# A change to a kernel

A Trainium2 kernel in Tile. Each change is traced through the code before it is run; then its result is given, and at the end why.

## The inputs

From the reference program:

~~~python
kernel_name = 'mk_recurrent_d2_jaxref_r8_1112e0'
~~~

The reference program's inputs, by name, type and shape:

~~~text
L0_attn_x: float32 [16, 256, 128]
L0_attn_W_qkv: float32 [384, 128]
L0_attn_W_out: float32 [128, 128]
L0_attn_b_out: float32 [128]
L0_ffn_gate_w: float32 [128, 8]
L0_ffn_w1: float32 [8, 128, 64]
L0_ffn_b1: float32 [8, 64]
L0_ffn_w2: float32 [8, 64, 128]
L0_ffn_b2: float32 [8, 128]
L1_attn_theta_K: float32 [128, 128]
L1_attn_theta_V: float32 [128, 128]
L1_attn_theta_Q: float32 [128, 128]
L1_attn_W0: float32 [128, 128]
L1_attn_b0: float32 [128]
L1_ffn_Wg: float32 [128, 8]
L1_ffn_W1: float32 [8, 128, 512]
L1_ffn_b1: float32 [8, 512]
L1_ffn_W2: float32 [8, 512, 128]
L1_ffn_b2: float32 [8, 128]
~~~

## The kernel

This version passes the check below. Lines that stand in the diff are not repeated here, as marked.

~~~python
from contextlib import ExitStack
import numpy as np
import concourse.bass as bass
import concourse.tile as tile
from concourse import mybir
from concourse.bass import ds, ts
from concourse.masks import make_identity
from concourse._compat import with_exitstack
from concourse.ap import dram_disjoint_views
from concourse.bass import IndirectOffsetOnAxis
F32 = mybir.dt.float32
BF16 = mybir.dt.bfloat16
I32 = mybir.dt.int32
AF = mybir.ActivationFunctionType
ALU = mybir.AluOpType
AX = mybir.AxisListType
PSUM = bass.MemoryType.PSUM
P = 128
E = 8
G = 8
# ... lines 21 to 27 stand in the diff
ROW = P + 2
PADS = 6
NFILL = 43
NROW = NFILL * PADS * P
assert NROW == (E * CAP + 1) * SLOT
NPAD = NS * SLOT
NRES = NPAD + 2 * NT * P
PIN = NT * 2
WROW = 2 * 4 * P + 4 + P
BATCH = 8
OFF = 1e30
LN_EPS = 1e-5
ATT_EPS = 1e-6
TOP_EPS = 1e-9
ETA = float(np.float32(0.01) * np.float32(2.0 / 128))
def _constants():
    s = np.arange(P)[:, None]
    t = np.arange(P)[None, :]
    out = [t // BLK < s // BLK, s <= t]
    sel = np.zeros((P, 4 * P), bool)
    for e in range(E):
        sel[e, e * 64:(e + 1) * 64] = True
# ... lines 50 to 55 stand in the diff
    ctx: ExitStack,
    tc: tile.TileContext,
    x, wqkvT, woutT, bout, gate0, w1_0, b1_0, w2_0, b2_0,
    thKT, thVT, thQT, W0T, b0, gate1, w1_1, b1_1, w2_1, b2_1, consts, out,
):
    nc = tc.nc
    wp = ctx.enter_context(tc.tile_pool(name="weights", bufs=1))
    keep = ctx.enter_context(tc.tile_pool(name="keep", bufs=1))
    p2 = ctx.enter_context(tc.tile_pool(name="p2", bufs=2))
    p3 = ctx.enter_context(tc.tile_pool(name="p3", bufs=3))
    ps_h = ctx.enter_context(tc.tile_pool(name="ps_h", bufs=3, space=PSUM))
    ps_y = ctx.enter_context(tc.tile_pool(name="ps_y", bufs=2, space=PSUM))
    ps_t = ctx.enter_context(tc.tile_pool(name="ps_t", bufs=3, space=PSUM))
    hbm = ctx.enter_context(tc.tile_pool(name="hbm", bufs=1, space=bass.MemoryType.DRAM))
    xs = x.rearrange("(g i p) d -> g p i d", p=P, i=4)
    outs = out.rearrange("(g i p) d -> g p i d", p=P, i=4)
    X = []
    for g in range(G):
        xt = keep.tile([P, 4, P], F32, tag=f"x{g}", name=f"x{g}")
        nc.sync.dma_start(out=xt, in_=xs[g])
        X.append(xt)
    def load(eng, shape, src, name):
        t = wp.tile(shape, F32, tag=name, name=name)
        eng.dma_start(out=t, in_=src)
        return t
    ident = wp.tile([P, P], F32, tag="ident", name="ident")
    make_identity(nc, ident)
    eps_t = wp.tile([P, 1], F32, tag="eps_t", name="eps_t")
    nc.gpsimd.memset(eps_t, LN_EPS)
    wqkv_sb = load(nc.scalar, [P, 3 * P], wqkvT, "wqkv_sb")
    wout_sb = load(nc.scalar, [P, P], woutT, "wout_sb")
    WKVG = wp.tile([P, 2 * P + E], F32, tag="WKVG", name="WKVG")
    nc.scalar.dma_start(out=WKVG[:, 0:P], in_=wqkvT[:, P:2 * P])
    nc.scalar.dma_start(out=WKVG[:, 2 * P:], in_=gate0)
    bout_bc = load(nc.scalar, [P, P], bout.partition_broadcast(P), "bout_bc")
    consts_sb = load(nc.scalar, [P, consts.shape[1]], consts, "consts_sb")
# ... lines 92 to 103 stand in the diff
    res = hbm.tile([NRES, P], F32, name="res")
    wv = wts.rearrange("(e p) w -> e p w", p=P)
    for e in range(E):
        nc.sync.dma_start(out=wv[e, :, 0:4 * P], in_=w1_1[e])
        nc.sync.dma_start(
            out=wv[e, :, 4 * P:8 * P].rearrange("f (c d) -> f c d", c=4),
            in_=w2_1[e].rearrange("(c f) d -> f c d", f=P),
        )
        nc.sync.dma_start(out=wv[e, :, 8 * P:8 * P + 4], in_=b1_1[:, ts(e, 4)])
        nc.sync.dma_start(out=wv[e, :, 8 * P + 4:], in_=b2_1[e].partition_broadcast(P))
    pad = p3.tile([P, PADS, ROW], F32, tag="xw", name="pad", bufs=3)
    nc.gpsimd.memset(pad, 0.0)
    rows_q = rows.rearrange("(q p j) w -> q p j w", q=NFILL, p=P)
    for q in range(NFILL):
        nc.sync.dma_start(out=rows_q[q], in_=pad)
    nc.sync.dma_start(out=res[ds(NRES - P, P), :], in_=pad[:, 0, 0:P])
    spare = keep.tile([P, NS, 2], I32, tag="spare", name="spare")
    nc.gpsimd.iota(spare, pattern=[[SLOT, NS], [P, 2]], base=0, channel_multiplier=1)
    to = keep.tile([P, NT, 2], I32, tag="to", name="to")
    nc.gpsimd.iota(to, pattern=[[2, NT], [1, 2]], base=NPAD, channel_multiplier=PIN)
    earlier = consts_sb[:, 0:P]
    upto = consts_sb[:, P:2 * P]
    sel_sb = consts_sb[0:E, ds(2 * P, 4 * P)]
    at = 6 * P
    falling = consts_sb[:, ds(at, E)].unsqueeze(2)
# ... lines 129 to 138 stand in the diff
    nc.scalar.copy(wvT, wvp)
# ... lines 140 to 149 stand in the diff
        nc.scalar.copy(thT, thp)
        wrp = ps_t.tile([P, P], F32, tag="t", name=f"wrp{j}")
        nc.tensor.matmul(wrp, lhsT=thT, rhs=W0_sb, start=True, stop=True)
        if j == 0:
# ... lines 154 to 170 stand in the diff
    def stats(g, mv):
        for i in range(4):
            st = p3.tile([P, 6], F32, tag="st", name=f"st{g}_{i}")
            nc.vector.bn_stats(st, X[g][:, i, :])
            nc.vector.bn_aggr(mv[:, i, :], st)
    def centre(mv, rstd, n):
        nb = p3.tile([P, n], F32, tag=f"nb{n}", name="nb")
        nc.vector.scalar_tensor_tensor(nb, mv[:, :, 0], -1.0, rstd, ALU.mult, ALU.mult)
        return nb
    def turned(layer, g, xn):
        tp = ps_t.tile([P, 4, P], F32, tag="t", name=f"tp{layer}_{g}")
        for i in range(4):
            nc.tensor.transpose(tp[:, i, :], xn[:, i, :], ident)
        xnT = keep.tile([P, 4, P], F32, tag=f"xnT{g}", name=f"xnT{layer}_{g}")
        nc.scalar.copy(xnT, tp)
        return xnT
    def norm0(g):
        mv = p3.tile([P, 4, 2], F32, tag="mv", name=f"mv0_{g}")
        stats(g, mv)
        rstd = p3.tile([P, 4], F32, tag="rstd", name=f"rstd0_{g}")
        nc.scalar.activation(rstd, mv[:, :, 1], AF.Sqrt, bias=eps_t)
        nc.vector.reciprocal(rstd, rstd)
        nb = centre(mv, rstd, 4)
        xn = p2.tile([P, 4, P], F32, tag="xn", name=f"xn0_{g}")
        for i in range(4):
            nc.scalar.activation(
                xn[:, i, :], X[g][:, i, :], AF.Identity, bias=nb[:, i:i + 1], scale=rstd[:, i:i + 1]
            )
        return turned(0, g, xn)
    def inverse_root(v, n):
        V = nc.vector
        a, y, h = (p3.tile([P, n], F32, tag=t, name=t) for t in ("ir_a", "ir_y", "ir_h"))
        i = p3.tile([P, n], I32, tag="ir_i", name="ir_i")
        V.tensor_scalar(a, v, LN_EPS, None, ALU.add)
        V.tensor_scalar(i, a.bitcast(I32), 1, None, ALU.logical_shift_right)
        V.tensor_scalar(h, a, -0.5, None, ALU.mult)
        V.tensor_scalar(y.bitcast(I32), i, -1.0, 1597463007.0, ALU.mult, ALU.add)
        for _ in range(3):
            V.tensor_tensor(a, y, y, ALU.mult)
# ... lines 210 to 216 stand in the diff
        rstd = inverse_root(mv[:, :, 1], BATCH)
        nb = centre(mv, rstd, BATCH)
        out = []
        for h in range(2):
            g = 2 * q + h
            XW[g] = p3.tile([P, 2, 4, ROW], F32, tag="xw", name=f"xw{g}", bufs=3)
            xn = XW[g][:, 0, :, 0:P]
            for i in range(4):
                j = 4 * h + i
                nc.scalar.activation(
                    xn[:, i, :], X[g][:, i, :], AF.Identity, bias=nb[:, j:j + 1], scale=rstd[:, j:j + 1]
                )
            xnT = turned(1, g, xn)
# ... lines 230 to 245 stand in the diff
            return p2.tile(shape, F32, tag=f"{what}{n}", name=f"{what}_{name}", bufs=2 if n == BATCH else 1)
        def over(ap):
            return ap.unsqueeze(1).to_broadcast(sh)
        def reduce(out, in_, op):
            nc.vector.tensor_reduce(out, in_.rearrange("p e i -> p i e"), AX.X, op)
        V = nc.vector
        D, V1, ex = (tl(x, sh) for x in ("d_d", "d_v", "d_ex"))
        O = tl("d_o", [P, 2, E, n])
        m, r = tl("d_m", [P, n]), tl("d_r", [P, n])
        fall = falling.to_broadcast(sh)
        reduce(m, L, ALU.max)
        V.tensor_tensor(D, L, over(m), ALU.subtract)
        nc.scalar.activation(ex, D, AF.Tanh, scale=0.5)
        V.scalar_tensor_tensor(V1, D, 0.0, fall, ALU.is_equal, ALU.mult)
        reduce(r, V1, ALU.max)
        V.tensor_tensor(O[:, 0], V1, over(r), ALU.is_equal)
        V.scalar_tensor_tensor(D, O[:, 0], -3.0e38, D, ALU.mult, ALU.min)
        reduce(m, D, ALU.max)
        V.tensor_tensor(V1, D, over(m), ALU.is_equal)
        V.tensor_tensor(V1, V1, fall, ALU.mult)
        reduce(r, V1, ALU.max)
        V.tensor_tensor(O[:, 1], V1, over(r), ALU.is_equal)
        V.tensor_scalar(D, ex, -1.0, 1.0, ALU.mult, ALU.add)
        V.reciprocal(D, D)
        V.scalar_tensor_tensor(ex, ex, 1.0, D, ALU.add, ALU.mult)
        return O, ex, V1, r, reduce, tl
    def gate0(half, L, mask, u):
# ... lines 273 to 289 stand in the diff
        V = nc.vector
        O, ex, V1, r, reduce, tl = two_best(L, n, f"d{q}")
        S, OV = tl("d_s", sh), tl("d_ov", sh2)
        V.tensor_tensor(S, O[:, 0], O[:, 1], ALU.add)
        SC = tl("d_sc", sh)
        V.tensor_tensor_scan(
            SC.rearrange("p e i -> p (e i)"), not_first, S.rearrange("p e i -> p (e i)"),
            0.0, ALU.mult, ALU.add,
        )
        V.tensor_tensor(V1, SC, S, ALU.subtract)
        cp = ps_t.tile([P, E * n + E], F32, tag="t", name=f"cp{q}")
        nc.tensor.matmul(cp[:, 0:E * n], lhsT=strict, rhs=S.rearrange("p e i -> p (e i)"), start=True, stop=False)
        nc.tensor.matmul(cp[:, 0:E * n], lhsT=ones_sq, rhs=V1.rearrange("p e i -> p (e i)"), start=False, stop=True)
        last = tl("d_last", [P, E])
        V.tensor_copy(last, SC[:, :, n - 1])
        nc.tensor.matmul(cp[:, E * n:], lhsT=ones_sq, rhs=last, start=True, stop=True)
        V.tensor_tensor(
            S, cp[:, 0:E * n].rearrange("p (e i) -> p e i", e=E), free.unsqueeze(2).to_broadcast(sh), ALU.add
        )
        V.tensor_tensor(free, free, cp[:, E * n:], ALU.add)
# ... lines 310 to 317 stand in the diff
        V.scalar_tensor_tensor(r, r, TOP_EPS, at[:, 0, :], ALU.mult, ALU.add)
        V.tensor_tensor(r, r, at[:, 1, :], ALU.add)
        V.reciprocal(r, r)
        for h in range(BATCH // 4):
            V.tensor_tensor(
# ... lines 323 to 335 stand in the diff
        V.tensor_tensor(nb, free[0:1], region[0:1], ALU.subtract)
        V.tensor_scalar(nb, nb, 1.0 / SLOT, (SLOT - 1) / (2.0 * SLOT), ALU.mult, ALU.add)
        V.tensor_scalar(nb, nb, 12582912.0, None, ALU.add)
        V.tensor_scalar(nb, nb, 12582912.0, None, ALU.subtract)
        ends = keep.tile([1, E], F32, tag="d_ends", name="d_ends")
        V.tensor_tensor_scan(ends, ones_sq[0:1, 0:E], nb, 0.0, ALU.mult, ALU.add)
        sh = [1, NS, E]
        le = keep.tile(sh, F32, tag="d_le", name="d_le")
        V.tensor_tensor(
            le, ends.unsqueeze(1).to_broadcast(sh), slot_no.unsqueeze(2).to_broadcast(sh), ALU.is_le
        )
        sx = keep.tile([1, NS], F32, tag="d_sx", name="d_sx")
        V.tensor_reduce(sx, le, AX.X, ALU.add)
        expert = keep.tile([1, NS], I32, tag="expert", name="expert")
        V.tensor_scalar(expert, sx, float(E - 1), None, ALU.min)
        V.tensor_tensor(le, le, nb.unsqueeze(1).to_broadcast(sh), ALU.mult)
        st = keep.tile([1, NS], F32, tag="d_st", name="d_st")
        V.tensor_reduce(st, le, AX.X, ALU.add)
        V.scalar_tensor_tensor(st, sx, float(CAP), st, ALU.mult, ALU.subtract)
        V.tensor_tensor(st, st, slot_no, ALU.add)
        where = keep.tile([1, NS], I32, tag="where", name="where")
        V.tensor_scalar(where, st, float(E * CAP), None, ALU.min)
        return expert, where
    def attention(g, xnT, logits):
        qp = ps_h.tile([P, 4, P], F32, tag="h", name=f"qp{g}")
        nc.tensor.matmul(qp, lhsT=wqkv_sb[:, 0:P], rhs=xnT, start=True, stop=True)
# ... lines 362 to 381 stand in the diff
            sp = ps_y.tile([P, 2, P + 1], F32, tag="y", name=f"sp{g}_{b}")
# ... lines 383 to 403 stand in the diff
            nc.tensor.matmul(
                hp, lhsT=w1_0sb[:, ts(q, 2), :].rearrange("p e h -> p (e h)"), rhs=xnT, start=True, stop=False
# ... lines 406 to 453 stand in the diff
                TB[0:m, 0:j + 1, j].unsqueeze(2).to_broadcast(sh), ALU.mult,
            )
            nc.vector.tensor_tensor(TB[0:m, 0:j + 1, j + 1:], TB[0:m, 0:j + 1, j + 1:], t, ALU.add)
            yield
# ... lines 458 to 479 stand in the diff
            a = ps_t.tile([P, 4, P], F32, tag="t", name=f"sa{b}" + n)
            nc.tensor.matmul(a[:, 0, :], lhsT=K[:, 2 * b, :], rhs=K[:, 2 * b + 1, :], start=True, stop=True)
            nc.tensor.matmul(a[:, 1:3, :], lhsT=K[:, 2 * b, :], rhs=Q[:, ts(b, 2), :], start=True, stop=True)
            nc.tensor.matmul(a[:, 3, :], lhsT=K[:, 2 * b + 1, :], rhs=Q[:, 2 * b + 1, :], start=True, stop=True)
            Sb = p2.tile([P, 4, P], F32, tag=("T", "TT")[b], name=f"S{b}" + n)
            nc.vector.scalar_tensor_tensor(Sb, a, 1.0, mKQ, ALU.add, ALU.mult)
            S.append(Sb)
            yield
        mp = ps_t.tile([P, 4, P], F32, tag="t", name="mp" + n)
        for j in range(4):
            nc.tensor.matmul(mp[:, j, :], lhsT=B[:, j, :], rhs=D[:, j, :], start=True, stop=True)
        MT = p2.tile([P, 4, P], F32, tag="U", name="MT" + n)
        nc.scalar.copy(MT, mp)
        yield
        EE = []
        for c in range(2):
            def two(name, lhs, rhs):
                p = ps_t.tile([P, 2, P], F32, tag="t", name=name + n)
                for b in range(2):
# ... lines 499 to 509 stand in the diff
            nc.scalar.copy(y, yp)
            yield
            e = y
            for k in range(NB - 1):
                p = two(f"e{c}{k}p", lambda b: MT[:, 2 * b + c, :], lambda b: e[:, b, :])
                en = p2.tile([P, 2, P], F32, tag=f"e{c}", name=f"e{c}{k}" + n)
                nc.vector.tensor_tensor(en, p, y, ALU.add)
                e = en
                yield
            EE.append(e)
        op = ps_t.tile([P, 4, P], F32, tag="t", name="op" + n)
        for b in range(2):
# ... lines 522 to 528 stand in the diff
    WT, XG, XT, HT = {}, {}, {}, {}
    def fetch(s, table):
        why = "the numbers are sums of comparisons and counts, capped"
        e, at = (
            nc.values_load(
                t[0:1, s:s + 1], engines=[mybir.EngineType.SP], min_val=0, max_val=top,
                skip_runtime_bounds_check_because=why,
            )
            for t, top in zip(table, (E - 1, E * CAP))
        )
        xg = p3.tile([P, 2, ROW], F32, tag="xg", name=f"xg{s}", bufs=4)
        nc.sync.dma_start(out=xg, in_=rows_s[ds(at, 1)].rearrange("o h p w -> p (o h) w"))
        wt = p3.tile([P, WROW], F32, tag="wt", name=f"wt{s}", bufs=4)
        nc.sync.dma_start(out=wt, in_=wv[ds(e, 1)].rearrange("o p w -> (o p) w"))
        XG[s], WT[s] = xg, wt
    def turn(s):
        xg = XG.pop(s)
        go = p3.tile([P, 2, 2], F32, tag="go", name=f"go{s}", bufs=6)
        nc.vector.tensor_copy(go[:, :, 0], xg[:, :, P])
        nc.vector.tensor_tensor(go[:, :, 1].bitcast(I32), xg[:, :, P + 1].bitcast(I32), spare[:, s, :], ALU.max)
        xp = ps_t.tile([P, 2, P], F32, tag="t", name=f"xp{s}")
        for h in range(2):
            nc.tensor.transpose(xp[:, h, :], xg[:, h, 0:P], ident)
        xgT = p2.tile([P, SLOT], F32, tag="xgT", name=f"xgT{s}")
        nc.vector.tensor_copy(xgT, xp.rearrange("p h t -> p (h t)"))
        XT[s] = xgT, go
    def hidden(s):
        wt, xgT = WT[s], XT[s][0]
        hT = p2.tile([P, 4, SLOT], F32, tag="hT", name=f"hT1_{s}")
        for c2 in range(2):
            hp = ps_h.tile([P, 2, SLOT], F32, tag="h", name=f"hp1_{s}_{c2}")
            for c in range(2):
                nc.tensor.matmul(hp[:, c], lhsT=wt[:, ts(2 * c2 + c, P)], rhs=xgT, start=True, stop=True)
            for c in range(2):
                j = 8 * P + 2 * c2 + c
                nc.scalar.activation(hT[:, 2 * c2 + c], hp[:, c], AF.Gelu, bias=wt[:, j:j + 1])
        HT[s] = hT
        return hT
    def result(s):
        wt, hT, go = WT.pop(s), HT.pop(s), XT.pop(s)[1]
        yp = ps_y.tile([P, 2, P], F32, tag="y", name=f"yp1_{s}")
        for h in range(2):
            for c in range(4):
                nc.tensor.matmul(
                    yp[:, h, :], lhsT=hT[:, c, ts(h, P)], rhs=wt[:, ds(4 * P + c * P, P)],
                    start=(c == 0), stop=(c == 3),
                )
        y = p3.tile([P, 2, P], F32, tag="y", name=f"y{s}")
        nc.vector.tensor_tensor(y, yp, rep(wt[:, 8 * P + 4:], 2), ALU.add)
        for h in range(2):
            nc.vector.tensor_scalar(y[:, h, :], y[:, h, :], go[:, h, 0:1], None, ALU.mult)
        for h in range(2):
            nc.gpsimd.indirect_dma_start(
                out=parts_y[2 * s + h],
                out_offset=IndirectOffsetOnAxis(ap=go[:, h, 1:2].bitcast(I32), axis=0),
                in_=y[:, h, :], in_offset=None,
            )
    res_by = res[ds(NPAD, P * PIN), :].rearrange("(p i) d -> p i d", p=P)
    def gathered(g):
        tag = ("xw", "wt", "wt", "xw", "wt", "wt", "xw", "hT")[g]
        pool, bufs = (p2, 2) if tag == "hT" else (p3, {"xw": 3, "wt": 4}[tag])
        t = pool.tile([P, 4, 2, P], F32, tag=tag, name=f"fk{g}", bufs=bufs)
        eng = (nc.sync, nc.scalar)[g % 2]
        eng.dma_start(out=t.rearrange("p i k d -> p (i k) d"), in_=res_by[:, ts(g, 8), :])
# ... lines 593 to 621 stand in the diff
    for g in range(G):
        mixture0(g, xnT0[g], s0[g], mask, u)
        if g >= 2 and g % 2 == 0:
# ... lines 625 to 633 stand in the diff
            for one in (a, b):
                next(one)
                yield
    def steps():
# ... lines 638 to 649 stand in the diff
    done = 0
    for s in range(NS):
        for half in range(2):
            if half == 0:
                if s + 3 < NS:
                    fetch(s + 3, table)
                if s + 1 < NS:
                    last = hidden(s + 1)
            else:
# ... lines 659 to 672 stand in the diff
    from concourse.bass_utils import run_bass_kernel_spmd as run
    a = {name: np.asarray(v) for name, v in inputs.items()}
    laid = {
        "x": a["L0_attn_x"].reshape(NT * P, P),
        "wqkvT": a["L0_attn_W_qkv"].T,
        "woutT": a["L0_attn_W_out"].T,
        "bout": a["L0_attn_b_out"],
        "gate0": a["L0_ffn_gate_w"],
        "w1_0": a["L0_ffn_w1"],
        "b1_0": a["L0_ffn_b1"].reshape(4, P).T,
        "w2_0": a["L0_ffn_w2"],
        "b2_0": a["L0_ffn_b2"],
        "thKT": a["L1_attn_theta_K"].T,
        "thVT": a["L1_attn_theta_V"].T,
        "thQT": a["L1_attn_theta_Q"].T,
        "W0T": a["L1_attn_W0"].T,
        "b0": a["L1_attn_b0"],
        "gate1": a["L1_ffn_Wg"],
        "w1_1": a["L1_ffn_W1"],
        "b1_1": a["L1_ffn_b1"].reshape(E * 4, P).T,
        "w2_1": a["L1_ffn_W2"],
        "b2_1": a["L1_ffn_b2"],
        "consts": _constants(),
    }
    nc = bacc.Bacc("TRN2", target_bir_lowering=False, num_devices=1)
    arrays, args = {}, []
    for name, v in laid.items():
        v = np.ascontiguousarray(v)
        arrays[f"in_{name}_dram"] = v
        args.append(nc.dram_tensor(f"in_{name}_dram", v.shape, mybir.dt.from_np(v.dtype), kind="ExternalInput").ap())
    args.append(nc.dram_tensor("out_0_dram", (NT * P, P), F32, kind="ExternalOutput").ap())
    with tile.TileContext(nc) as tc:
        tile_kernel(tc, *args)
    r = run(nc, [arrays], core_ids=[0])
    return r.results[0]["out_0_dram"].reshape(16, 256, P)
~~~

## The check

Each version is built for the chip and then run in the instruction-level simulator with its race detector on. The run must end, and the outputs must be finite and agree with the reference within bounds. A version can fail by a data race, a semaphore race, a deadlock, NaN or inf, wrong values, a read of memory that it has not written, or a refusal by the build. The simulator fills memory that was never written with NaN and refuses most reads of bytes that still belong to an earlier tile. Tile gives a tile its slot at its first write; tiles of one tag take their slots in the order in which the code first writes them, while other ready work may be reordered; a deadlock over slots is found when the kernel is built.

## Change 1, to the kernel above

~~~diff
--- before.py
+++ after.py
@@ -21,7 +21,7 @@
 NT = 32
 BLK = 32
 NB = P // BLK
-STEPS = 15
+STEPS = 14
 SLOT = 256
 NS = (2 * NT * P + E * (SLOT - 1)) // SLOT
 CAP = NT * P // SLOT
@@ -50,6 +50,7 @@
     out.append(sel)
     for row in (E - np.arange(E), np.arange(E * BATCH) % BATCH > 0, np.arange(NS), np.arange(E) * CAP * SLOT):
         out.append(np.broadcast_to(row[None, :], (P, row.size)))
+    out.append(np.concatenate([s // E == np.arange(3), s % E == 0], axis=1))
     return np.concatenate(out, axis=1).astype(np.float32)
 @with_exitstack
 def tile_kernel(
@@ -92,12 +93,14 @@
     w1_0sb = load(nc.gpsimd, [P, E, 64], w1_0.rearrange("e d h -> d e h"), "w1_0sb")
     w2_0sb = load(nc.gpsimd, [P, 4, P], w2_0.rearrange("(q two) h d -> (two h) q d", two=2), "w2_0sb")
     b1_0sb = load(nc.gpsimd, [P, 4], b1_0, "b1_0sb")
-    b2_0sb = load(nc.gpsimd, [E, P], b2_0, "b2_0sb")
+    bias3 = wp.tile([3 * E, 2 * P], F32, tag="bias3", name="bias3")
+    for k in range(3):
+        nc.gpsimd.dma_start(out=bias3[ts(k, E), 0:P], in_=b2_0)
     thK_sb = load(nc.gpsimd, [P, P], thKT, "thK_sb")
     thQ_sb = load(nc.gpsimd, [P, P], thQT, "thQ_sb")
     thV_sb = load(nc.gpsimd, [P, P], thVT, "thV_sb")
     W0_sb = load(nc.gpsimd, [P, P], W0T, "W0_sb")
-    b0_bc = load(nc.gpsimd, [P, P], b0.partition_broadcast(P), "b0_bc")
+    nc.gpsimd.dma_start(out=bias3[:, P:], in_=b0.partition_broadcast(3 * E))
     gate1_sb = load(nc.gpsimd, [P, E], gate1, "gate1_sb")
     wts = hbm.tile([E * P, WROW], F32, name="wts")
     rows = hbm.tile([NROW, ROW], F32, name="rows")
@@ -129,10 +132,43 @@
     not_first = consts_sb[:, ds(at + E, E * BATCH)]
     slot_no = consts_sb[0:1, ds(at + E + E * BATCH, NS)]
     region = consts_sb[:, ds(at + E + E * BATCH + NS, E)]
+    third = consts_sb[0:3 * E, ds(at + 2 * E + E * BATCH + NS, 4)]
     ones_sq = wp.tile([P, P], F32, tag="ones_sq", name="ones_sq")
     nc.gpsimd.memset(ones_sq, 1.0)
+    minus_eta = wp.tile([P, 1], F32, tag="minus_eta", name="minus_eta")
+    nc.gpsimd.memset(minus_eta, -ETA)
     strict = wp.tile([P, P], F32, tag="strict", name="strict")
-    nc.vector.tensor_tensor(strict, upto, ident, ALU.subtract)
+    sel_off = wp.tile([E, 4 * P], BF16, tag="sel_off", name="sel_off")
+    mKQ = wp.tile([P, 4, P], F32, tag="mKQ", name="mKQ")
+    nc.gpsimd.memset(mKQ, -ETA)
+    free = keep.tile([P, E], F32, tag="free", name="free")
+    B2 = wp.tile([3 * E, P], BF16, tag="B2", name="B2")
+    starts = wp.tile([3 * E, P], BF16, tag="starts", name="starts")
+    B0 = wp.tile([3 * E, 2 * P + E], BF16, tag="B0", name="B0")
+    def prepare():
+        n = 3 * E
+        hi, mid = (p2.tile([n, 2 * P], BF16, tag=t, name=f"third_{t}") for t in ("e0", "e1"))
+        a, acc = (p2.tile([n, 2 * P], F32, tag=t, name=f"third_{t}") for t in ("R2", "y"))
+        V = nc.gpsimd
+        V.tensor_copy(hi, bias3)
+        V.tensor_tensor(a, bias3, hi, ALU.subtract)
+        V.tensor_copy(mid, a)
+        V.tensor_tensor(a, a, mid, ALU.subtract)
+        V.tensor_scalar(acc, hi, third[:, 0:1], None, ALU.mult)
+        V.tensor_scalar(bias3, mid, third[:, 1:2], None, ALU.mult)
+        V.tensor_tensor(acc, acc, bias3, ALU.add)
+        V.tensor_scalar(a, a, third[:, 2:3], None, ALU.mult)
+        V.tensor_tensor(B2, acc[:, 0:P], a[:, 0:P], ALU.add)
+        V.memset(B0, 0.0)
+        for k in range(2):
+            V.tensor_tensor(B0[:, ts(k, P)], acc[:, P:], a[:, P:], ALU.add)
+        V.tensor_copy(starts, third[:, 3:4].to_broadcast([n, P]))
+        V = nc.vector
+        V.tensor_tensor(strict, upto, ident, ALU.subtract)
+        V.tensor_scalar(sel_off, sel_sb, OFF, None, ALU.mult)
+        for j in (1, 3):
+            V.tensor_scalar(mKQ[:, j, :], upto, -ETA, None, ALU.mult)
+        V.tensor_copy(free, region)
     wvp = ps_t.tile([P, P], F32, tag="t", name="wvp")
     nc.tensor.transpose(wvp, wqkv_sb[:, 2 * P:], ident)
     wvT = p2.tile([P, P], F32, tag="kvs", name="wvT")
@@ -140,10 +176,8 @@
     wvo = ps_t.tile([P, P], F32, tag="t", name="wvo")
     nc.tensor.matmul(wvo, lhsT=wvT, rhs=wout_sb, start=True, stop=True)
     nc.vector.tensor_copy(WKVG[:, P:2 * P], wvo)
-    sel_off = wp.tile([E, 4 * P], BF16, tag="sel_off", name="sel_off")
-    nc.vector.tensor_scalar(sel_off, sel_sb, OFF, None, ALU.mult)
     WRO = wp.tile([P, 2 * P + E], F32, tag="WRO", name="WRO")
-    for j, th in enumerate((thK_sb, thQ_sb)):
+    def merged(j, th):
         thp = ps_t.tile([P, P], F32, tag="t", name=f"thp{j}")
         nc.tensor.transpose(thp, th, ident)
         thT = p2.tile([P, P], F32, tag="kvs", name=f"thT{j}")
@@ -154,17 +188,11 @@
             nc.vector.tensor_tensor(WRO[:, 0:P], wrp, thV_sb, ALU.subtract)
         else:
             nc.vector.tensor_copy(WRO[:, P:2 * P], wrp)
-    nc.vector.tensor_copy(WRO[:, 2 * P:], gate1_sb)
-    mKK = wp.tile([P, P], F32, tag="mKK", name="mKK")
-    nc.vector.tensor_scalar(mKK, earlier, -ETA, None, ALU.mult)
-    mKQ = wp.tile([P, 4, P], F32, tag="mKQ", name="mKQ")
-    nc.gpsimd.memset(mKQ, -ETA)
-    for j in (1, 3):
-        nc.vector.tensor_scalar(mKQ[:, j, :], upto, -ETA, None, ALU.mult)
+            nc.vector.tensor_copy(WRO[:, 2 * P:], gate1_sb)
     DT = [keep.tile([P, 4, P], F32, tag=f"DT{j}", name=f"DT{j}") for j in range(3)]
     for j in range(3):
         nc.gpsimd.memset(DT[j], 0.0)
-    blk_in = hbm.tile([P, NT, BLK], F32, name="blk_in")
+    kk_hbm = hbm.tile([P, NT, P], F32, name="kk_hbm")
     blk_out = hbm.tile([NT * NB, BLK, BLK], F32, name="blk_out")
     def rep(ap, n):
         return ap.unsqueeze(1).to_broadcast([ap.shape[0], n, ap.shape[1]])
@@ -210,7 +238,7 @@
             V.tensor_tensor(a, a, h, ALU.mult)
             V.scalar_tensor_tensor(y, a, 1.5, y, ALU.add, ALU.mult)
         return y
-    def norm1(q, logits):
+    def norm1(q):
         mv = p3.tile([P, BATCH, 2], F32, tag="mv1", name=f"mv1_{q}")
         for h in range(2):
             stats(2 * q + h, mv[:, ts(h, 4), :])
@@ -230,16 +258,15 @@
             nc.gpsimd.tensor_copy(XW[g][:, 1, :, 0:P], xn)
             for k in range(2):
                 nc.gpsimd.tensor_copy(XW[g][:, k, :, ROW - 1].bitcast(I32), to[:, ts(g, 4), k])
-            RO = keep.tile([P, 4, 2, P], F32, tag=f"RO{g}", name=f"RO{g}")
+            if h == 0:
+                RO = keep.tile([P, BATCH, 2 * P + E], F32, tag=f"RO{q}", name=f"RO{q}")
             for i in range(4):
                 rp = ps_h.tile([P, 2 * P + E], F32, tag="h", name=f"rp{g}_{i}")
-                nc.tensor.matmul(rp, lhsT=xnT[:, i, :], rhs=WRO, start=True, stop=True)
-                nc.vector.tensor_copy(logits[:, :, 4 * h + i], rp[:, 2 * P:])
-                nc.vector.tensor_tensor(
-                    RO[:, i], rp[:, 0:2 * P].rearrange("p (k d) -> p k d", k=2), rep(b0_bc, 2), ALU.add
-                )
-            out.append((xnT, RO))
-        return out
+                nc.tensor.matmul(rp, lhsT=xnT[:, i, :], rhs=WRO, start=True, stop=False)
+                nc.tensor.matmul(rp, lhsT=starts, rhs=B0, start=False, stop=True)
+                nc.scalar.copy(RO[:, 4 * h + i, :], rp)
+            out.append((xnT, RO[:, ts(h, 4), :]))
+        return out, RO[:, :, 2 * P:].rearrange("p i e -> p e i")
     def two_best(L, n, name):
         sh = [P, E, n]
         def tl(what, shape):
@@ -273,17 +300,17 @@
         n = NT // 2
         V = nc.vector
         O, ex, V1, r, reduce, tl = two_best(L, n, f"g{half}")
-        mk = mask[:, ts(half, n), :].rearrange("p i e -> p e i")
+        mk = mask[:, ts(half, n), 0:E].rearrange("p i e -> p e i")
         V.tensor_tensor(mk, O[:, 0], O[:, 1], ALU.add)
         V.tensor_tensor(V1, ex, mk, ALU.mult)
+        for k in (1, 2):
+            nc.gpsimd.tensor_copy(mask[:, ts(half, n), ts(k, E)], mask[:, ts(half, n), 0:E])
         reduce(r, ex, ALU.add)
         V.reciprocal(r, r)
         uh = u[:, ts(half, n)]
         reduce(uh, V1, ALU.add)
         V.scalar_tensor_tensor(uh, uh, 0.5, r, ALU.mult, ALU.mult)
     parts_r = dram_disjoint_views(rows, 2 * NT)
-    free = keep.tile([P, E], F32, tag="free", name="free")
-    nc.vector.tensor_copy(free, region)
     def dispatch(q, L):
         n = BATCH
         sh, sh2 = [P, E, n], [P, 2, E, n]
@@ -310,8 +337,8 @@
         V.tensor_tensor(OV, O, S.unsqueeze(1).to_broadcast(sh2), ALU.mult)
         at = tl("d_at", [P, 2, n])
         V.tensor_reduce(at, OV.rearrange("p k e i -> p k i e"), AX.X, ALU.add)
-        place = p2.tile([P, 2, n], I32, tag="d_place", name=f"place{q}")
-        V.tensor_copy(place, at)
+        places = tl("d_places", [P, 2, n])
+        V.tensor_copy(places, at)
         reduce(r, ex, ALU.add)
         V.tensor_tensor(OV, O, ex.unsqueeze(1).to_broadcast(sh2), ALU.mult)
         V.tensor_reduce(at, OV.rearrange("p k e i -> p k i e"), AX.X, ALU.add)
@@ -323,13 +350,16 @@
                 XW[2 * q + h][:, :, :, P], at[:, :, ts(h, 4)],
                 r[:, ts(h, 4)].unsqueeze(1).to_broadcast([P, 2, 4]), ALU.mult,
             )
-        for i in range(BATCH):
+        def send(i, convert):
+            place = p2.tile([P, 2], I32, tag="d_place", name=f"place{q}_{i}", bufs=4)
+            tc.keep_in_program_order(convert(place, places[:, :, i]))
             for k in range(2):
                 nc.gpsimd.indirect_dma_start(
                     out=parts_r[2 * (BATCH * q + i) + k],
-                    out_offset=IndirectOffsetOnAxis(ap=place[:, k, i:i + 1], axis=0),
+                    out_offset=IndirectOffsetOnAxis(ap=place[:, k:k + 1], axis=0),
                     in_=XW[2 * q + i // 4][:, k, i % 4, :], in_offset=None,
                 )
+        sends.extend((send, i) for i in range(BATCH))
     def slot_table():
         V = nc.vector
         nb = keep.tile([1, E], F32, tag="d_nb", name="d_nb")
@@ -362,20 +392,22 @@
         qT = p2.tile([P, 4, P], F32, tag="U", name=f"qT{g}")
         nc.vector.tensor_scalar(qT, qp, 0.0, ATT_EPS, ALU.max, ALU.add)
         k = p2.tile([P, 4, P], F32, tag="T", name=f"k{g}")
-        v = p2.tile([P, 4, P + 1], F32, tag="TT", name=f"v{g}")
-        nc.gpsimd.memset(v[:, :, P:], 1.0)
+        v = p2.tile([P, 4, 1 + P + E], F32, tag="TT", name=f"v{g}")
+        nc.gpsimd.memset(v[:, :, 0:1], 1.0)
         for i in range(4):
             kvp = ps_h.tile([P, 2 * P + E], F32, tag="h", name=f"kvp{g}_{i}")
             nc.tensor.matmul(kvp, lhsT=xnT[:, i, :], rhs=WKVG, start=True, stop=True)
             nc.vector.tensor_scalar(k[:, i, :], kvp[:, 0:P], 0.0, ATT_EPS, ALU.max, ALU.add)
-            nc.scalar.copy(v[:, i, 0:P], kvp[:, P:2 * P])
-            nc.vector.tensor_copy(logits[:, :, 4 * (g % 4) + i], kvp[:, 2 * P:])
-        s = keep.tile([P, 4, 2, P], F32, tag=f"RO{g}", name=f"s0_{g}")[:, :, 0, :]
+            nc.scalar.copy(v[:, i, 1:], kvp[:, P:])
+        nc.gpsimd.tensor_copy(logits[:, :, ts(g % 4, 4)], v[:, :, 1 + P:].rearrange("p i e -> p e i"))
+        if g % 2 == 0:
+            S0[g // 2] = keep.tile([P, BATCH, 2 * P + E], F32, tag=f"RO{g // 2}", name=f"s0_{g}")
+        s = S0[g // 2][:, ts(g % 2, 4), 0:P]
         kw = ps_t.tile([P, 2, P + 1], F32, tag="t", name=f"kw{g}")
         for b in range(2):
             for c in range(2):
                 j = 2 * b + c
-                nc.tensor.matmul(kw[:, b, :], lhsT=k[:, j, :], rhs=v[:, j, :], start=(c == 0), stop=(c == 1))
+                nc.tensor.matmul(kw[:, b, :], lhsT=k[:, j, :], rhs=v[:, j, 0:P + 1], start=(c == 0), stop=(c == 1))
         kws = p2.tile([P, 2, P + 1], F32, tag="kws", name=f"kws{g}")
         nc.scalar.copy(kws, kw)
         for b in range(2):
@@ -383,21 +415,21 @@
             for c in range(2):
                 nc.tensor.matmul(sp[:, c, :], lhsT=qT[:, 2 * b + c, :], rhs=kws[:, b, :], start=True, stop=True)
             z = p3.tile([P, 2], F32, tag="z", name=f"z{g}_{b}")
-            nc.vector.tensor_scalar(z, sp[:, :, P], ATT_EPS, None, ALU.add)
+            nc.vector.tensor_scalar(z, sp[:, :, 0], ATT_EPS, None, ALU.add)
             nc.vector.reciprocal(z, z)
             for c in range(2):
                 nc.vector.scalar_tensor_tensor(
-                    s[:, 2 * b + c, :], sp[:, c, 0:P], z[:, c:c + 1], bout_bc, ALU.mult, ALU.add
+                    s[:, 2 * b + c, :], sp[:, c, 1:], z[:, c:c + 1], bout_bc, ALU.mult, ALU.add
                 )
         return s
     def mixture0(g, xnT, s, mask, u):
-        mp = ps_t.tile([E, 4, P], F32, tag="t", name=f"mp0_{g}")
+        mp = ps_t.tile([3 * E, 4, P], F32, tag="t", name=f"mp0_{g}")
         for i in range(4):
             nc.tensor.transpose(mp[:, i, :], mask[:, 4 * g + i, :], ident)
-        mT = p2.tile([E, 4, P], F32, tag="mT", name=f"mT{g}")
+        off = p2.tile([E, 4, P], BF16, tag="off", name=f"off{g}")
+        nc.scalar.activation(off, mp[0:E], AF.Copy, bias=-1.0)
+        mT = p2.tile([3 * E, 4, P], BF16, tag="mT", name=f"mT{g}")
         nc.scalar.copy(mT, mp)
-        off = p2.tile([E, 4, P], BF16, tag="off", name=f"off{g}")
-        nc.scalar.activation(off, mp, AF.Copy, bias=-1.0)
         hT2 = [p2.tile([P, 2, 4, P], F32, tag="hT", name=f"hT0_{g}_{h}") for h in range(2)]
         for q in range(4):
             hp = ps_h.tile([P, 4, P], F32, tag="h", name=f"hp0_{g}_{q}")
@@ -406,48 +438,54 @@
             )
             nc.tensor.matmul(hp, lhsT=sel_off[:, ts(q, P)], rhs=off, start=False, stop=True)
             nc.scalar.activation(hT2[q // 2][:, q % 2], hp, AF.Gelu, bias=b1_0sb[:, q:q + 1])
+            if sends:
+                send, i = sends.pop(0)
+                send(i, nc.scalar.copy)
         yp = ps_y.tile([P, 4, P], F32, tag="y", name=f"yp0_{g}")
         for i in range(4):
             for q in range(4):
                 nc.tensor.matmul(yp[:, i, :], lhsT=hT2[q // 2][:, q % 2, i, :], rhs=w2_0sb[:, q, :], start=(q == 0), stop=False)
-            nc.tensor.matmul(yp[:, i, :], lhsT=mT[:, i, :], rhs=b2_0sb, start=False, stop=True)
-        t = p2.tile([P, 4, P], F32, tag="U", name=f"t0_{g}")
-        a = p2.tile([P, 4, P], F32, tag="T", name=f"a0_{g}")
+            nc.tensor.matmul(yp[:, i, :], lhsT=mT[:, i, :], rhs=B2, start=False, stop=True)
+        f = p2.tile([P, 4, P], F32, tag="U", name=f"f0_{g}")
+        t = p2.tile([P, 4, P], F32, tag="T", name=f"t0_{g}")
         for i in range(4):
-            ui = u[:, 4 * g + i:4 * g + i + 1]
-            nc.scalar.activation(t[:, i, :], yp[:, i, :], AF.Tanh, scale=ui)
-            nc.vector.scalar_tensor_tensor(a[:, i, :], yp[:, i, :], ui, s[:, i, :], ALU.mult, ALU.mult)
-        nc.vector.scalar_tensor_tensor(a, t, 1.0, a, ALU.add, ALU.mult)
-        nc.vector.tensor_tensor(X[g], X[g], a, ALU.add)
+            nc.scalar.activation(f[:, i, :], yp[:, i, :], AF.Copy, scale=u[:, 4 * g + i:4 * g + i + 1])
+        nc.scalar.activation(t, f, AF.Tanh)
+        nc.vector.scalar_tensor_tensor(f, t, 1.0, f, ALU.add, ALU.mult)
+        nc.vector.tensor_tensor(f, f, s, ALU.mult)
+        nc.vector.tensor_tensor(X[g], X[g], f, ALU.add)
     def keys(g, xnT):
         n = f"_{g}"
         pp = ps_t.tile([P, 4, P], F32, tag="t", name="projk" + n)
         nc.tensor.matmul(pp, lhsT=thK_sb, rhs=xnT, start=True, stop=True)
         K = keep.tile([P, 4, P], F32, tag=f"K{g}", name="K" + n)
         nc.scalar.copy(K, pp)
+        qp = ps_t.tile([P, 4, P], F32, tag="t", name="projq" + n)
+        nc.tensor.matmul(qp, lhsT=thQ_sb, rhs=xnT, start=True, stop=True)
+        nc.scalar.copy(xnT, qp)
         kk = ps_t.tile([P, 4, P], F32, tag="t", name="kk" + n)
         for i in range(4):
             nc.tensor.matmul(kk[:, i, :], lhsT=K[:, i, :], rhs=K[:, i, :], start=True, stop=True)
-        cb = p2.tile([P, 4, BLK], F32, tag="cb", name="cb" + n)
-        for i in range(NB):
-            q = ts(i, BLK)
-            nc.vector.tensor_scalar(cb[q], kk[q, :, q], 1.0, -ETA, ALU.add, ALU.mult)
-        nc.sync.dma_start(out=blk_in[:, ts(g, 4), :], in_=cb)
+        cb = p2.tile([P, 4, P], F32, tag="TT", name="cb" + n)
+        nc.scalar.activation(cb, kk, AF.Identity, bias=minus_eta, scale=-ETA)
+        nc.sync.dma_start(out=kk_hbm[:, ts(g, 4), :], in_=cb)
         return K
     NH = NT // 2
     def invert_blocks(half):
         m = NB * NH
-        NBK = p2.tile([P, BLK, BLK], F32, tag="hT", name=f"NBK{half}")
-        src = blk_in.rearrange("(i s) c t -> c i s t", i=NB)
+        NBK, TB = (
+            p3.tile([P, BLK, BLK], F32, tag=("wt", "xw")[half], name=f"{t}{half}", bufs=(4, 3)[half])
+            for t in ("NBK", "TB")
+        )
+        src = kk_hbm.rearrange("(i c) s t -> i s c t", i=NB)
         for i in range(NB):
-            nc.sync.dma_start(out=NBK[i * NH:(i + 1) * NH], in_=src[ts(half, NH), i])
-        TB = p2.tile([P, BLK, BLK], F32, tag="hT", name=f"TB{half}")
+            nc.sync.dma_start(out=NBK[i * NH:(i + 1) * NH], in_=src[i, ts(half, NH), :, ts(i, BLK)])
         nc.vector.memset(TB[0:m], 0.0)
         nc.vector.memset(TB[0:m].rearrange("p c r -> p (c r)")[:, ::BLK + 1], 1.0)
         for j in range(BLK - 1):
             n = BLK - 1 - j
             sh = [m, j + 1, n]
-            tmp = p2.tile([P, (BLK // 2) ** 2], F32, tag="tmp", name=f"inv{half}_{j}")
+            tmp = p2.tile([P, (BLK // 2) ** 2], F32, tag="tmp", name=f"inv{half}_{j}", bufs=1)
             t = tmp[0:m, 0:(j + 1) * n].rearrange("p (c r) -> p c r", r=n)
             nc.vector.tensor_tensor(
                 t, NBK[0:m, j, j + 1:].unsqueeze(1).to_broadcast(sh),
@@ -458,22 +496,16 @@
         nc.sync.dma_start(out=blk_out[ts(half, m)], in_=TB[0:m])
         yield
     blk_by = blk_out.rearrange("(h i c) s r -> h i s c r", h=2, i=NB)
-    def solve(g, xnT, K, RO):
+    def solve(g, Q, K, RO):
         n = f"_{g}"
+        R, O = RO[:, :, 0:P], RO[:, :, P:2 * P]
         D = DT[g % 3]
         for i in range(NB):
             q = ts(i, BLK)
             nc.sync.dma_start(out=D[q, :, q], in_=blk_by[g // 4, i, :, ts(g % 4, 4), :])
-        qp = ps_t.tile([P, 4, P], F32, tag="t", name="projq" + n)
-        nc.tensor.matmul(qp, lhsT=thQ_sb, rhs=xnT, start=True, stop=True)
-        Q = p2.tile([P, 4, P], F32, tag="fk0", name="Q" + n)
-        nc.scalar.copy(Q, qp)
-        yield
-        kk = ps_t.tile([P, 4, P], F32, tag="t", name="kk2" + n)
-        for i in range(4):
-            nc.tensor.matmul(kk[:, i, :], lhsT=K[:, i, :], rhs=K[:, i, :], start=True, stop=True)
         B = p2.tile([P, 4, P], F32, tag="xn", name="B" + n)
-        nc.vector.scalar_tensor_tensor(B, kk, 1.0, rep(mKK, 4), ALU.add, ALU.mult)
+        nc.sync.dma_start(out=B, in_=kk_hbm[:, ts(g, 4), :])
+        nc.vector.tensor_tensor(B, B, rep(earlier, 4), ALU.mult)
         yield
         S = []
         for b in range(2):
@@ -499,11 +531,11 @@
                     nc.tensor.matmul(p[:, b, :], lhsT=lhs(b), rhs=rhs(b), start=True, stop=True)
                 return p
             if c == 0:
-                r = RO[:, 0:4:2, 0, :]
+                r = R[:, 0:4:2, :]
             else:
                 rp = two("r2p", lambda b: S[b][:, 0, :], lambda b: EE[0][:, b, :])
                 r = p2.tile([P, 2, P], F32, tag="R2", name="R2" + n)
-                nc.vector.tensor_tensor(r, rp, RO[:, 1:4:2, 0, :], ALU.add)
+                nc.vector.tensor_tensor(r, rp, R[:, 1:4:2, :], ALU.add)
                 yield
             yp = two(f"y{c}p", lambda b: D[:, 2 * b + c, :], lambda b: r[:, b, :])
             y = p2.tile([P, 2, P], F32, tag="y", name=f"y{c}" + n)
@@ -522,7 +554,7 @@
             nc.tensor.matmul(op[:, 2 * b, :], lhsT=S[b][:, 1, :], rhs=EE[0][:, b, :], start=True, stop=True)
             nc.tensor.matmul(op[:, 2 * b + 1, :], lhsT=S[b][:, 2, :], rhs=EE[0][:, b, :], start=True, stop=False)
             nc.tensor.matmul(op[:, 2 * b + 1, :], lhsT=S[b][:, 3, :], rhs=EE[1][:, b, :], start=False, stop=True)
-        nc.vector.tensor_tensor(RO[:, :, 1, :], op, RO[:, :, 1, :], ALU.add)
+        nc.vector.tensor_tensor(O, op, O, ALU.add)
         yield
     parts_y = dram_disjoint_views(res, 2 * NS)
     rows_s = rows.rearrange("(b h p) w -> b h p w", h=2, p=P)
@@ -593,29 +625,32 @@
         return t
     def last_add(g, s, both):
         f = p2.tile([P, 4, P], F32, tag=("U", "xn")[g % 2], name=f"f{g}")
-        eng = (nc.vector, nc.gpsimd)[g % 2]
-        eng.tensor_tensor(f, both[:, :, 0, :], both[:, :, 1, :], ALU.add)
+        nc.vector.tensor_tensor(f, both[:, :, 0, :], both[:, :, 1, :], ALU.add)
         nc.scalar.activation(f, f, AF.Silu)
         nc.vector.tensor_tensor(f, f, s, ALU.mult)
         nc.vector.tensor_tensor(X[g], X[g], f, ALU.add)
     def some(work, n):
         for _ in range(n):
             next(work, None)
-    mask = keep.tile([P, NT, E], F32, tag="mask", name="mask")
+    mask = keep.tile([P, NT, 3 * E], F32, tag="mask", name="mask")
     u = keep.tile([P, NT], F32, tag="u", name="u")
-    xnT0, s0 = [], []
+    xnT0, s0, S0, sends = [], [], {}, []
     for g in range(G):
         if g % 4 == 0:
             logits0 = p2.tile([P, E, NT // 2], F32, tag="logits0", name=f"logits0_{g}")
         xnT0.append(norm0(g))
         s0.append(attention(g, xnT0[g], logits0))
+        if g == 1:
+            prepare()
         if g % 4 == 3:
             gate0(g // 4, logits0, mask, u)
+    for j, th in enumerate((thK_sb, thQ_sb)):
+        merged(j, th)
     XW, first, K1, blocks = {}, [], [], []
     def second(q):
-        logits1 = p2.tile([P, E, BATCH], F32, tag="logits1", name=f"logits1_{q}")
-        first.extend(norm1(q, logits1))
-        dispatch(q, logits1)
+        pair, logits = norm1(q)
+        first.extend(pair)
+        dispatch(q, logits)
         K1.extend(keys(g, first[g][0]) for g in (2 * q, 2 * q + 1))
         if q % 2:
             blocks.append(invert_blocks(q // 2))
@@ -625,9 +660,11 @@
             second(g // 2 - 1)
         if blocks:
             some(blocks[0], 10)
+    some(blocks[0], BLK)
+    while sends:
+        send, i = sends.pop(0)
+        send(i, nc.scalar.copy)
     second(G // 2 - 1)
-    some(blocks[0], BLK)
-    table = slot_table()
     def both(g):
         a, b = (solve(j, first[j][0], K1[j], first[j][1]) for j in (g, g + 1))
         for _ in range(STEPS):
@@ -638,12 +675,14 @@
         for g in range(0, G, 2):
             yield from both(g)
     work = steps()
+    for n in range(2 * STEPS):
+        some(work, 1)
+        if sends:
+            send, i = sends.pop(0)
+            send(i, nc.vector.tensor_copy)
+    table = slot_table()
     for s in range(3):
         fetch(s, table)
-    for _ in range(STEPS):
-        some(work, 2)
-        some(blocks[1], 2)
-    some(blocks[1], BLK)
     turn(0)
     hidden(0)
     turn(1)
@@ -659,14 +698,16 @@
                 if s + 2 < NS:
                     turn(s + 2)
                 result(s)
-            due = min(6 * STEPS, (2 * s + half + 1) * 6 * STEPS // (2 * NS - 6))
+            some(blocks[1], 2)
+            due = (2 * s + half + 1) * 6 * STEPS // (2 * NS + 2)
             some(work, due - done)
             done = due
+    some(work, 6 * STEPS - done)
     warm = p3.tile([P, 1], F32, tag="warm", name="warm", bufs=1)
     nc.scalar.activation(warm, last[:, 3, 0:1], AF.Silu)
     sums = [gathered(g) for g in range(G)]
     for g in range(G):
-        last_add(g, first[g][1][:, :, 1, :], sums[g])
+        last_add(g, first[g][1][:, :, P:2 * P], sums[g])
         (nc.sync, nc.scalar)[g % 2].dma_start(out=outs[g], in_=X[g])
 def kernel(**inputs):
     import concourse.bacc as bacc
~~~

### Trace

1. The hunks, in order.
- `STEPS` 15 to 14. `_constants` gains four columns.
- `b2_0sb` and `b0_bc` go, and `bias3` [24,256] arrives. `third`, `minus_eta`, `B2`, `starts`, `B0` and `prepare()` are new. `strict`, `sel_off`, `free` and slices 1 and 3 of `mKQ` are now filled in `prepare`.
- The WRO loop becomes `merged`. `mKK` goes. `blk_in` becomes `kk_hbm` [128,32,128].
- `norm1`: one `RO{q}` tile [P,8,264] per pair, bias added by a matmul, logits read from it.
- `gate0`: `mask` widens to 24 columns. `dispatch`: scatters are deferred into `sends`, with `d_place` [P,2] in 4 slots.
- `attention`: the ones column of `v` moves to 0, and `s` lives in `RO{g//2}`. `mixture0`: bf16 `mT`, new tail, sends.
- `keys`: Q overwrites `xnT`, and `cb` uses tag "TT". `invert_blocks`: tags "wt" and "xw", `tmp` with one slot. `solve`: B comes from DRAM, one yield fewer.
- The driver order, the `due` formula and `last_add` change.

2. Constants. The columns before the new ones are 6P, then E, 64, NS, E. `third` starts at `at + 2 * E + E * BATCH + NS`, which is exactly that sum. Rows 0-7 hold [1,0,0], rows 8-15 [0,1,0], rows 16-23 [0,0,1], and the fourth column is 1 at rows 0, 8 and 16. The width is loaded from `consts.shape[1]`, so it closes.

3. Three-way split. `hi` is bf16 of the bias, `a` the remainder, `mid` its bf16, and `a` then the last remainder. `acc` keeps hi on rows 0-7 and mid on rows 8-15, and `a` keeps the last part on rows 16-23. B2 rows k*8+e therefore hold part k of b2_0[e]. `bias3` is fully written: columns 0:P by three 8-row DMAs, columns P: by a 24-row broadcast. It is overwritten only after its last read as bias. All operands are SBUF, so GpSimd may touch them.

4. Does the matmul with `starts` and `B0` add b0 once? `starts` is 1 in rows 0, 8 and 16, so each output row gets hi+mid+rest of b0 in columns 0:256. `V.memset(B0, 0.0)` leaves 0 in the eight gate columns. Shapes are lhsT [24,128] and rhs [24,264], with output 264*4 = 1056 bytes, inside a bank. The first matmul has `start=True, stop=False` over the same columns and the second `start=False`. By the Trainium skill's PSUM page the second adds where the bit is set, and the first set all of those columns. Good.

5. Mask copies. `gate0` writes columns 0:8, and GpSimd copies them to 8:16 and 16:24 before any `mixture0`. The transpose gives [24,128] per i, and `mp` takes 2048 bytes. `off` reads `mp[0:E]`, [8,4,128], matching `sel_off`. `mT` holds 0 and 1, exact in bf16, so mT times B2 sums three parts of each chosen bias.

6. Who writes the moved tiles first? `prepare` runs after attention(1). `strict` and `free` are first read in dispatch(0), `sel_off` in mixture0(0), `mKQ` in solve: all later. `merged` for j 0 and 1 fills WRO columns 0:128, 128:256 and 256:264 before second(0). Closed.

7. Attention. `v` columns 1:137 get `kvp[:, P:]`, 136 wide. Column 0 is 1, and `v[:, j, 0:P + 1]` is 129 wide. So sp column 0 is the normaliser and 1: the values, as now read. The logits copy takes 1+P: (8 wide), rearranged to [P,8,4], into `ts(g % 4, 4)`. It matches.

8. Is `RO{q}` reused too early? S0 for pair q is last read in mixture0(2q+1). second(0), (1) and (2) follow mixture0(2), (4) and (6), and second(3) follows mixture0(7). Every old reader is traced before the new first write. Both halves of a pair write `RO[:, 4 * h + i, :]` in full, so the logits view [P,8,8] and `R`, `O` are all written. The s0 tile's columns past P are never read.

9. Mixture tail. Before: (tanh(yu)+1)*(yu*s). Now f=yu, t=tanh f, f=(t+1)f, f=f*s. Equal algebra. Scale as a [P,1] pointer on a ScalarE activation is a form the Trainium skill's ScalarE page gives. The Copy function has its own operand handling there, which leaves a small uncertainty.

10. Sends and slots. second(0) queues 8; mixture0(3) and mixture0(4) each issue 4, so none remain at second(1). The same holds for 5 and 6 before second(2). Mixture0(7) issues 4 and the `while` drains 4 before second(3). The last 8 go in the first 8 of 28 work trips, before `slot_table` and `fetch`. Tag "xw" order is pad, XW0, XW1, XW2 (pad's slot), XW3 (XW0's slot), and so on, always after the scatters of the evicted tile. `place` has 4 slots, and scatter readers free them without needing later work. `places` holds whole numbers well below 2^24, so the int32 conversion is exact on either engine. `send` binds its `q` and `places` in dispatch's own frame. The reused `i` in mixture0's q loop is reset by the next `for i`. `tc.keep_in_program_order` is an unseen helper.

11. Keys. K and all `rp` matmuls read `xnT` before `nc.scalar.copy(xnT, qp)`, and solve then takes it as Q with the same [P,4,P]. `cb` = -ETA*kk - ETA, the old product. `minus_eta` is memset in advance.

12. Index of `src`: partition i*32+c, so `src[i, ts(half, NH), :, ts(i, BLK)]` is [16,32,32]: chunk, row in block, column in block i. The destination `NBK[i*16:(i+1)*16]` agrees with `blk_by`'s (h i c). B times `earlier` gives the old masked product, and `rep(earlier, 4)` is [P,4,P].

13. Yields in solve: B 1, S 2, MT 1, c=0: 1+3, c=1: 1+1+3, end 1, which makes 14. `STEPS = 14` matches, so no StopIteration and nothing left over. A pair is 28 steps, four pairs 112.

14. Does pair (4,5) read `blk_out` before half 1 is written? NS = 10232//256 = 39. The loop has 78 trips. `some(blocks[1], 2)` precedes the work, and its 32 yields end at trip 16, where due is 16*84//80 = 16. Pair (4,5) starts at step 29 of the 84, at trip 28 (2352//80 = 29). The order is right. At trip 78 due is 81, and `some(work, 6 * STEPS - done)` runs the last 3.

15. Slots for half 1: NBK and TB take two "xw" slots after XW5 and XW6, whose scatters are traced. Half 0 uses "wt" and ends before fetch(0). Sizes are 4096 bytes against 4624 and 4160. `gathered` comes last. With `tmp` at one slot, each product is consumed before the next is written.

16. Space. Removed: fk0 4096, the `mT` halving 2048, tmp 1024, cb 1024, logits1 512, mKK, b0_bc and b2_0sb 1536. Added: mask 2048, RO 1024, bias3 1024, small bf16 tiles 1040, v 256. The total shrinks.

17. Weighing. No step leaves a fault. The riskiest new access is half 1's `blk_out` read in solve(4), closed by `some(blocks[1], 2)` finishing at trip 16 against trip 28. Left over are the unseen ordering helper and slight rounding shifts near a top-two tie. The forecast is a pass.

Verdict before the run: it passes the check (chance of passing: 84 in 100).

### Result

The version passed the check.

## Why change 1 passed

A near version deadlocked:

~~~text
DeadlockException: Deadlock detected!
Tile B_2_2801 (needed by I-2802, InstDMACopy from kernel.py::507) is waiting for a slot of tag 'xn' of pool 'p2' (bufs=2); all of that tag's slots are held by B_0_2467, B_1_2482.
Tile xw5_1949 (needed by I-1962, InstTensorCopy from kernel.py::260) is waiting for a slot of tag 'xw' of pool 'p3' (bufs=3); all of that tag's slots are held by xw2_1516, xw3_1548, xw4_1917.
If the tiles on a line above must be live at the same time, raise bufs= for their tag or give some of them another tag.
  line 745, in kernel: with tile.TileContext(nc) as tc:
~~~

From that version to this one:

~~~diff
--- before.py
+++ after.py
@@ -439,5 +439,5 @@
             nc.tensor.matmul(hp, lhsT=sel_off[:, ts(q, P)], rhs=off, start=False, stop=True)
             nc.scalar.activation(hT2[q // 2][:, q % 2], hp, AF.Gelu, bias=b1_0sb[:, q:q + 1])
-            if q % 2 and sends:
+            if sends:
                 send, i = sends.pop(0)
                 send(i, nc.scalar.copy)
~~~

The easiest place to break is the deferred scatter. `sends.extend((send, i) for i in range(BATCH))` leaves the last readers of the `xw` tiles to later calls, and tag "xw" has three slots. First writes follow code order: pad, xw0, xw1, xw2, xw3, xw4, xw5. So xw5 needs a slot from xw2, xw3 or xw4, and since `tc.keep_in_program_order` holds the `place` copies in code order here, all of xw2's scatters have to come before it in the code.

With `if sends:` each `mixture0` issues 4 sends. Calls 3 and 4 empty the first eight before `second(1)`. Calls 5 and 6 empty the next eight before `second(2)` writes xw4 and xw5.

With `if q % 2 and sends:` each call issues 2. Calls 3 to 6 issue 8, all from xw0 and xw1, so xw2 and xw3 still have their 8 scatters queued when `second(2)` is traced. The message shows this: xw5 waits on xw2, xw3, xw4. The missing scatters come later in the code, and `tc.keep_in_program_order` holds their `place` copies there, likely behind work that itself needs xw5, so that slot never frees. The second line, B_2 waiting on B_0 and B_1, is likely a consequence of the same stall.

The rule is the stated slot order with the count of sends, whose `place` copies `tc.keep_in_program_order` holds in code order, and the message confirms the slot wait. It is found at build, so no program reaches a chip.

The trace in hindsight. The forecast was right. Step 10 decided it: 4 sends in each of mixture0(3) and mixture0(4), none left at `second(1)`, and the same before `second(2)`, then 4 plus 4 drained before `second(3)`. Recounted, that holds. The 14 yields, 28 steps per pair, trips 16 and 28, and the final 3 steps also recount. Step 17 named a different access as the riskiest; it is ordered, but the near version broke in step 10's count. Step 10 also rested on the unseen helper `tc.keep_in_program_order`, and step 9 left a doubt on Copy with a pointer scale. The pass settles both for the simulator only.

To carry over. When a tile's last readers are moved into a queue drained elsewhere, count the drains between each enqueue and the first write of the tile that takes that slot, and check that every reader of the evicted tile comes earlier in the code.
